# A change to a kernel

A Trainium2 kernel in Tile. Each change is traced through the code before it is run; then its result is given, and at the end why.

## The inputs

The reference program's inputs, by name, type and shape:

~~~text
x: float32 [2, 512, 256]
ctx_1024: float32 [2, 1024, 256]
mask_BxS2_if0: int32 [2, 1024]
g_xattn: float32 [4]
g_ffn: float32 [4]
L0_xattn_Wk: float32 [256, 256]
L0_xattn_bk: float32 [256]
L0_xattn_Wv: float32 [256, 256]
L0_xattn_bv: float32 [256]
L0_xattn_Wq: float32 [256, 256]
L0_xattn_bq: float32 [256]
L0_xattn_Woff: float32 [80, 256]
L0_xattn_boff: float32 [80]
L0_xattn_Wo: float32 [256, 256]
L0_xattn_bo: float32 [256]
L0_ffn_rhs: float32 [256, 256]
L1_xattn_Wq: float32 [16, 256, 8]
L1_xattn_Wk: float32 [16, 256, 8]
L1_xattn_Wv: float32 [16, 256, 8]
L1_xattn_Wo: float32 [128, 256]
L1_ffn_Wg: float32 [256, 8]
L1_ffn_bg: float32 [8]
L1_ffn_W1: float32 [8, 256, 1024]
L1_ffn_W2: float32 [8, 1024, 256]
L2_xattn_Wq: float32 [256, 256]
L2_xattn_bq: float32 [256]
L2_xattn_Wk: float32 [256, 256]
L2_xattn_bk: float32 [256]
L2_xattn_Wv: float32 [256, 256]
L2_xattn_bv: float32 [256]
L2_xattn_Wo: float32 [256, 256]
L2_xattn_bo: float32 [256]
L2_ffn_w1_w: float32 [1024, 256]
L2_ffn_w1_s: float32 [1024]
L2_ffn_w2_w: float32 [1024, 256]
L2_ffn_w2_s: float32 [1024]
L2_ffn_h1_w: float32 [1024, 1024]
L2_ffn_h1_s: float32 [1024]
L2_ffn_h2_w: float32 [1024, 1024]
L2_ffn_h2_s: float32 [1024]
L2_ffn_w3_w: float32 [256, 1024]
L2_ffn_w3_s: float32 [256]
L3_xattn_Wq: float32 [256, 32]
L3_xattn_bq: float32 [32]
L3_xattn_Wk: float32 [256, 32]
L3_xattn_bk: float32 [32]
L3_xattn_Wv: float32 [256, 32]
L3_xattn_bv: float32 [32]
L3_xattn_Wo: float32 [32, 256]
L3_xattn_bo: float32 [256]
L3_ffn_W_r: float32 [256, 256]
L3_ffn_W_k: float32 [256, 256]
L3_ffn_W_v: float32 [256, 256]
L3_ffn_mu_r: float32 [256]
L3_ffn_mu_k: float32 [256]
~~~

## The kernel

This version passes the check below. Parts that the changes do not touch are left out, as marked.

~~~python
from contextlib import ExitStack
import numpy as np
import concourse.bacc as bacc
import concourse.bass as bass
import concourse.tile as tile
from concourse import mybir
from concourse.bass import ts
from concourse.bass_utils import run_bass_kernel_spmd
from concourse.masks import make_identity
from concourse._compat import with_exitstack
# ... lines 11 to 16 stand in the diff
P = 128
B, S, D = 2, 512, 256
M = 1024
T = B * S
NB = T // P
BPB = S // P
DC = D // P
NH0, NK, HD0 = 16, 5, 16
NSMP = NH0 * NK
HID = 1024
HC = HID // P
NE = 8
CAP = 192
HCAP = CAP // 2
LN_EPS = 1e-5
MAGIC = 12582912.0
ROWS = {
    "g": 8, "boff": 80, "bq0": 256, "bo0": 256, "bg": 8,
    "bo2": 256, "w3s": 256, "bo3": 256,
}
COLS = {
    "bk0": 2, "bv0": 2, "bq0": 2, "heads": 64, "bq2": 4, "bk2": 2, "bv2": 2, "bv3": 1, "bk3": 1, "w1s": 8, "w2s": 8, "h1s": 8, "h2s": 8,
    "bq3": 2, "mur": 2, "muk": 2, "ends": 28,
}
def _offsets(sizes):
    at, out = 0, {}
    for name, n in sizes.items():
        out[name] = slice(at, at + n)
        at += n
    return out, at
ROW_AT, NROW = _offsets(ROWS)
COL_AT, NCOL = _offsets(COLS)
def ts_(i, n):
    return slice(i * n, (i + 1) * n)
def _bc(ap, shape):
    return ap.broadcast_to(shape)
class _Net:
    def __init__(self, ctx: ExitStack, tc: tile.TileContext, d, out):
# ... lines 55 to 60 left out
        self.sm = pool("sm", 3)
        self.pss = pool("pss", 2, space=bass.MemoryType.PSUM)
        self.ps1 = pool("ps1", 4, space=bass.MemoryType.PSUM)
        self.dram = pool("dram", 1, space=bass.MemoryType.DRAM)
        self.flip = 0
    def after_layer_0(self):
        self.big = self.ctx.enter_context(self.tc.tile_pool(name="big", bufs=1))
    def wide(self, name):
        return lambda shape: self.big.tile(shape, F32, tag="wide", name=name, bufs=4)
    def copy(self, out, in_):
        self.flip ^= 1
        if self.flip:
            self.nc.scalar.copy(out, in_)
        else:
            self.nc.vector.tensor_copy(out, in_)
    def row(self, name):
        return self.rows[:, ROW_AT[name]]
    def col(self, name):
        return self.cols[:, COL_AT[name]]
    def weight(self, name, k, n, pool, tag, **kw):
        w = pool.tile([P, k // P, n], F32, tag=tag, name=f"w_{name}", **kw)
        self.nc.sync.dma_start(w, self.d[name].rearrange("(c p) n -> p c n", p=P))
        return w
    def setup(self):
# ... lines 85 to 94 left out
        self.ones = self.const.tile([P, P], F32, name="ones")
        nc.vector.memset(self.ones, 1.0)
        self.tg = self.const.tile([P, 8], F32, name="tg")
    def load_context(self, half, b):
        for dc in range(DC):
            at = b * M + half * S
            self.nc.sync.dma_start(
                self.ctxT[:, dc, b, ts(half, S)], self.d["ctxT"][ts(dc, P), at : at + S]
# ... lines 103 to 106 left out
    def statistics(self, blocks=range(NB), in_order=False):
        nc = self.nc
        stay = self.tc.keep_in_program_order if in_order else lambda i: i
        st = self.sm.tile([P, NB, 6], F32, tag="st", name="st")
        mv = self.sm.tile([P, NB, 2], F32, tag="mv", name="mv")
# ... lines 112 to 114 left out
        rs = self.sm.tile([P, NB], F32, tag="rs", name="rs")
# ... lines 116 to 122 left out
        nb = self.sm.tile([P, NB], F32, tag="nb", name="nb")
        at = slice(blocks.start, blocks.stop)
        nc.vector.scalar_tensor_tensor(
            nb[:, at], mean[:, at], -1.0, rs[:, at], ALU.mult, ALU.mult
        )
        return mean, rs, nb
    def normalized(self, n, stats, h=None):
        if h is None:
            h = self.wk.tile([P, D], F32, tag="h", name="h", bufs=2)
        if len(stats) == 2:
            mean, rs = stats
            self.nc.vector.tensor_scalar(
                h, self.x[:, n, :], mean[:, n : n + 1], rs[:, n : n + 1], ALU.subtract, ALU.mult
            )
        else:
            _, rs, nb = stats
            self.nc.scalar.activation(
                h, self.x[:, n, :], AF.Identity, bias=nb[:, n : n + 1], scale=rs[:, n : n + 1]
            )
        return h
    def norm_transposed(self, blocks=range(NB), hT=None, in_order=False):
        stats = self.statistics(blocks, in_order)
        if hT is None:
            hT = self.hp.tile([P, DC, T], F32, tag="hT", name="hT")
        for n2 in range(blocks.start // 2, blocks.stop // 2):
            tp = self.ps1.tile([P, DC, 2, P], F32, tag="one", name="tp")
            for k in range(2):
                h = self.normalized(2 * n2 + k, stats)
                for dc in range(DC):
                    self.nc.tensor.transpose(tp[:, dc, k, :], h[:, ts(dc, P)], self.ident)
            self.copy(hT[:, :, ts(n2, 2 * P)], tp.rearrange("p c k t -> p c (k t)"))
        return hT
    def gated(self, bias, gate):
        t = self.wk.tile([P, D], F32, tag="bias", name="bias", bufs=1)
        self.nc.gpsimd.tensor_scalar(t, bias, self.tg[:, gate : gate + 1], None, ALU.mult)
# ... lines 158 to 161 left out
    def residual(self, n, ps, gate):
        nc = self.nc
        nc.vector.scalar_tensor_tensor(
            self.x[:, n, :], ps, self.tg[:, gate : gate + 1], self.x[:, n, :], ALU.mult, ALU.add
        )
    def project_out(self, n, o, width, w, gate, bank, copy):
# ... lines 168 to 174 left out
        copy(oT[:cp, :ncc, :], tp[:cp, :ncc, :])
        ps = bank(D)
# ... lines 177 to 180 left out
        self.residual(n, ps, gate)
    def sampled_attention(self):
        nc, tc = self.nc, self.tc
        with ExitStack() as ctx:
            lp = ctx.enter_context(tc.tile_pool(name="l0", bufs=1))
            self.ctx0 = lp.tile([P, DC, T], F32, name="ctx0")
            bad = lp.tile([P, 1], I32, name="bad")
            ln = lp.tile([P, 4, B], F32, name="ln")
            hT = self.hp.tile([P, DC, T], F32, tag="hT", name="hT")
            with tc.tile_pool(name="l0w", bufs=1) as wp:
                wq, wo = self.window_attention(lp, wp, hT, ln, bad)
            flag = nc.values_load(bad[0:1, 0:1], min_val=0, max_val=1)
            with tc.If(flag != 0):
                self.gathered_attention(hT, wq, ln)
            for n in range(NB):
                ps = self.ps1.tile([P, D], F32, tag="one", name="pso0")
# ... lines 197 to 202 left out
    def lengths(self, ln, mi):
        nc = self.nc
        mf = self.sm.tile([P, B, M // P], F32, tag="mf", name="mf")
        self.tc.keep_in_program_order(nc.vector.tensor_copy(mf, mi))
        ms = self.sm.tile([P, B], F32, tag="ms", name="ms")
        nc.vector.tensor_reduce(ms, mf, AX.X, ALU.add)
        pm = self.ps1.tile([P, B], F32, tag="one", name="pm")
        nc.tensor.matmul(pm, lhsT=self.ones, rhs=ms, start=True, stop=True)
# ... lines 211 to 216 left out
    def positions(self, lp):
        NS = NB * NSMP
        ii = lp.tile([P, NS], I32, tag="pr", bufs=6, name="ii")
# ... lines 220 to 226 left out
    def projected(self, w, c, b, src, tag="one"):
        ps = self.ps1.tile([P, S], F32, tag="one", name="pkv")
        for dc in range(DC):
            self.nc.tensor.matmul(
                ps, lhsT=w[:, dc, ts(c, P)], rhs=src[dc], start=(dc == 0), stop=(dc == DC - 1)
            )
        return ps
    def window_attention(self, op, lp, hT, ln, bad):
# ... lines 235 to 237 left out
        wq = self.weight("wqT0", D, D, op, "wq")
        wk = self.weight("wkT0", D, D, lp, "wk")
# ... lines 240 to 242 left out
        woff = self.weight("woffT0", D, NSMP, lp, "woff")
        first = ROW_AT["boff"].stop
        nc.sync.dma_start(self.rows[:, :first], self.d["rows"][:first].partition_broadcast(P))
        mask = self.sm.tile([P, B, M // P], I32, tag="mi", name="mi")
        nc.sync.dma_start(mask, self.d["mask"].rearrange("b (p c) -> p b c", p=P))
        warm = self.sm.tile([P, 1], F32, tag="ms", name="warm")
        tc.keep_in_program_order(nc.scalar.activation(warm, self.ones[:, :1], AF.Sqrt))
        self.load_context(0, 1)
        wv = self.weight("wvT0", D, D, lp, "wv")
# ... lines 252 to 256 left out
        ends = self.col("ends").rearrange("p (c b n) -> p c b n", c=DC, b=B)
        rT = self.weight("rhsT", D, D, lp, "rhsT")
        context = self.context_1(lp)
        next(context)
        wo = self.weight("woT0", D, D, op, "wo")
        heads = self.col("heads").rearrange("p (c h) -> p c h", c=DC)
        KW = lp.tile([P, DC, B, 520], F32, name="KW")
        VW = lp.tile([P, DC, B, 520], F32, name="VW")
        def inside(to, w, bias, b, c):
            ps = self.projected(w, c, b, [self.ctxT[:, dc, b, :S] for dc in range(DC)])
            nc.scalar.activation(
                to[:, c, b, 5 : 5 + S], ps, AF.Identity, bias=self.col(bias)[:, c : c + 1]
            )
        def edges(to, w, bias):
            ps = self.ps1.tile([P, DC, B, 7], F32, tag="one", name="edge")
            for c in range(DC):
# ... lines 273 to 277 left out
                for at, n in ((0, 5), (5, 2)):
                    nc.scalar.activation(
                        to[:, c, :, at + (at > 0) * S : at + (at > 0) * S + n],
                        ps[:, c, :, at : at + n], AF.Identity,
                        bias=self.col(bias)[:, c : c + 1],
                    )
        qT = lp.tile([P, DC, T], F32, name="qT0")
        def query(b, c):
            ps = self.projected(wq, c, b, [hT[:, dc, ts(b, S)] for dc in range(DC)])
            nc.scalar.activation(
                qT[:, c, ts(b, S)], ps, AF.Identity, bias=self.col("bq0")[:, c : c + 1]
            )
        self.norm_transposed(range(BPB), hT, in_order=True)
# ... lines 291 to 295 left out
        self.norm_transposed(range(BPB, NB), hT, in_order=True)
        edges(KW, wk, "bk0")
        shift = lp.tile([P, 5], F32, name="shift")
        for j, c in enumerate((2.0, 1.0, 0.0, -1.0, 0.5)):
# ... lines 300 to 311 left out
        A = lp.tile([P, NB, W, NH0], F32, name="A")
        nc.gpsimd.memset(A[:, :, NK:, :], 0.0)
        def between(n):
            for _ in range(n):
                next(context, None)
        def scores(b, sT):
            ps = [self.ps1.tile([P, S], F32, tag="one", name=f"ps0{w4}") for w4 in range(2)]
            for c in range(DC):
                q2 = _bc(qT[:, c, ts(b, S)].unsqueeze(1), [P, 2, S])
                for w4 in range(2):
                    for w2 in range(2):
                        w = 4 * w4 + 2 * w2
                        k = KW[:, c, b, w : w + S]
                        two = bass.AP(
# ... lines 326 to 328 left out
                        nc.vector.tensor_tensor(pr, q2, two, ALU.mult)
                        for i in range(2):
                            r = 32 * (2 * w2 + i)
# ... lines 332 to 336 left out
            for w4 in range(2):
                nc.scalar.copy(sT[:, w4, :], ps[w4])
            yield
        def by_token(sT):
            s = self.pss.tile([P, BPB, 2, 4, 32], F32, tag="sc", name="s0")
# ... lines 342 to 348 left out
            tp = self.ps1.tile([P, BPB, P], F32, tag="one", name="tpA")
# ... lines 350 to 354 left out
        def values(b, pool_adds):
            n = 1 if pool_adds else 2
            acc, due = [], []
            def sums():
                c, odd, pvs = due.pop()
                if odd == 0:
                    acc.append(self.ps1.tile([P, S], F32, tag="one", name="acc"))
# ... lines 362 to 372 left out
                    pw = [self.pss.tile([P, 2, S], F32, tag="sc", name="pw0") for _ in range(2)]
# ... lines 374 to 434 left out
        ps = self.ps1.tile([P, B], F32, tag="one", name="pcnt")
        nc.tensor.matmul(ps, lhsT=self.ones, rhs=fine[:, :B], start=True, stop=True)
# ... lines 437 to 453 left out
    def near_locations(self, lp, b, qT, woff, ln, pos, bp, below, shift, hat, fine):
        nc = self.nc
        N5 = BPB * NSMP
        ps = self.ps1.tile([P, BPB, NSMP], F32, tag="one", name="poff")
# ... lines 458 to 468 left out
        at = slice(b * N5, (b + 1) * N5)
        scale = lambda to, fr: nc.vector.tensor_scalar(
# ... lines 471 to 495 left out
    def window_weights(self, lp, b, s, hat, A):
# ... lines 497 to 501 left out
        sc, t = new("sc0", N5), new("sc1", N5)
        sw = s.rearrange("p n a w h -> p n (a w) h")
        for j in range(4):
            to = sc if j == 0 else t
# ... lines 506 to 512 left out
        flat = [P, N5 // NK, NK]
        nc.vector.tensor_reduce(mx, by_head(sc), AX.X, ALU.max)
        nc.vector.tensor_tensor(by_head(sc), by_head(sc), _bc(mx.unsqueeze(2), flat), ALU.subtract)
        nc.scalar.activation(sc, sc, AF.Exp, scale=0.5 * HD0**-0.5)
# ... lines 517 to 522 left out
        for j in range(4):
            at = A[:, b * BPB : (b + 1) * BPB, j : j + NK, :].rearrange("p n w h -> p n h w")
# ... lines 525 to 531 left out
    def gathered_attention(self, hT, wq, ln):
        nc, tc = self.nc, self.tc
        with ExitStack() as ctx:
# ... lines 535 to 540 left out
            for b in range(B):
                for j in range(M // P):
                    ps = self.pss.tile([P, 2, 512], F32, tag="sc", name="pkv")
# ... lines 544 to 552 left out
                    kv = lp.tile([P, NH0, 2, 32], F32, tag="kv", bufs=2, name="kv")
# ... lines 554 to 568 left out
                ps = self.ps1.tile([P, D], F32, tag="one", name="pq")
# ... lines 570 to 576 left out
            HB = NH0 // 2
            HS = HB * NK
# ... lines 579 to 596 left out
                tp = self.ps1.tile([P, DC, P], F32, tag="one", name="tpg")
# ... lines 598 to 614 left out
            ps = self.ps1.tile([P, NSMP], F32, tag="one", name="poff")
# ... lines 616 to 658 left out
        for w, at in ((wa, 0.0), (wb, -1.0)):
# ... lines 660 to 672 left out
    def sampled_block(self, l2, g, wa, wb, q, o, HB, HS):
        nc = self.nc
        kv = l2.tile([P, HS, 32], F32, tag="kvi", name="kvi")
# ... lines 676 to 687 left out
        sc = self.sm.tile([P, HB, NK], F32, tag="sc0", name="sc0")
# ... lines 689 to 692 left out
        nc.scalar.activation(sc, sc, AF.Exp, scale=HD0**-0.5)
# ... lines 694 to 722 left out
        tp = self.ps1.tile([P, DC, D], BF16, tag="one", name="tpr")
# ... lines 724 to 729 left out
        ps = self.ps1.tile([P, D], F32, tag="one", name="prs")
# ... lines 731 to 745 left out
        nc.vector.tensor_reduce(la, h4, AX.X, ALU.max, apply_absolute_value=True)
        nc.vector.tensor_scalar(la, la, 1e-12, 1.0 / 127.0, ALU.max, ALU.mult)
        nc.vector.reciprocal(lr, la)
        tp = self.pss.tile([P, BPB, DC, P], BF16, tag="sc", name="tpq")
# ... lines 750 to 757 left out
        ps = self.pss.tile([P, BPB, D], F32, tag="sc", name="pi8")
# ... lines 759 to 787 left out
    def keys(self, name, w, c, n, HD, bias, staged):
        nc = self.nc
        heads = slice(c * P // HD, c * P // HD + n // HD)
        for b in range(B):
            for t in range(M // 512):
                ps = self.ps1.tile([P, 512], F32, tag="one", name="pk")
# ... lines 794 to 806 left out
                at = b * M + t * 512
# ... lines 808 to 812 left out
                ps = self.ps1.tile([P, n], F32, tag="one", name="pv")
# ... lines 814 to 825 left out
    def context_1(self, lp):
# ... lines 827 to 830 left out
        v1 = [lp.tile([P, 512], F32, name=f"v1st{k}") for k in range(2)]
# ... lines 832 to 836 left out
        def to(b, j, ps):
# ... lines 838 to 842 left out
            at = ts(b * (M // P) + j, P)
# ... lines 844 to 847 left out
    def context_2(self):
# ... lines 849 to 852 left out
        V = [self.big.tile([P, M // P, 512], F32, tag=f"v{b}", name=f"V{b}") for b in range(B)]
        own = [self.own_columns(v.rearrange("p j c -> p (j c)"), 16) for v in V]
        def to(b, j, ps):
# ... lines 856 to 862 left out
    def loaded_keys(self, name, H, HD):
        nc = self.nc
        KT = []
        for g in range(H // 4):
            k = self.wide("KT")([P, B, M])
            nc.gpsimd.memset(k, 0.0)
            for h in range(4):
                nc.sync.dma_start(
                    k[32 * h : 32 * h + HD + 1].rearrange("r b m -> r (b m)"),
                    self.kd[name][4 * g + h],
                )
            KT.append(k)
        return KT
    def loaded_values(self, name, H):
        V = []
        for b in range(B):
            v = self.big.tile([P, M // P, H * 32], F32, tag=f"v{b}", name=f"V{b}")
            self.nc.sync.dma_start(
                v, self.vd[name][ts(b, M)].rearrange("(j p) c -> p j c", p=P)
            )
            V.append(v)
        return V
    def attention(
        self, name, KT, V, H, HD, scale, gate, before, bq=None, bv=None, bo=None, aside=None
    ):
# ... lines 888 to 897 left out
        banks = [self.ps1.tile([P, S], F32, tag="one", name=f"bank{k}") for k in range(4)]
# ... lines 899 to 901 left out
        hT = self.hp.tile([P, DC, T], F32, tag="hT", name="hT")
# ... lines 903 to 951 left out
        nms = [
            self.sm.tile([P, BPB, 4, 32], F32, tag=f"nms{k}", name=f"nms{k}", bufs=1)
# ... lines 954 to 958 left out
        N = len(groups)
# ... lines 960 to 962 left out
        part, augmented, later, out = {}, {}, [], {}
        def largest(u, ring=False):
# ... lines 965 to 967 left out
            if s == 0:
                part[n] = self.sm.tile([P, BPB, 2, 4], F32, tag="part", name="part", bufs=2)
            if ring:
                sc = [bank(512), bank(512)]
            else:
                both = self.pss.tile([P, 2, 512], F32, tag="sc", name="scores")
                sc = [both[:, 0, :], both[:, 1, :]]
# ... lines 975 to 980 left out
            to = part[n][:, k, half, 2 * pair : 2 * pair + 2]
# ... lines 982 to 1010 left out
        def values(n, j, e, at_end):
# ... lines 1012 to 1018 left out
            if j == 0:
                part["oT"] = self.big.tile([P, S], F32, tag="avT", name="avT", bufs=2)
# ... lines 1021 to 1024 left out
                t = self.big.tile([P, S], F32, tag="avj", name="avj", bufs=2)
                nc.scalar.copy(t, po)
                nc.gpsimd.tensor_tensor(part["oT"], part["oT"], t, ALU.add)
        def divided(n):
            b, g = groups[n]
            oT = part["oT"]
            if g == 0:
                out[b] = self.big.tile([P, BPB, HV], F32, tag="o4", name="o4", bufs=2)
# ... lines 1033 to 1037 left out
            rc = self.sm.tile([P, BPB, 4], F32, tag="rc", name="rc", bufs=2)
# ... lines 1039 to 1047 left out
        def finished(b, k):
            copy = self.copy if b else nc.vector.tensor_copy
            self.project_out(b * BPB + k, out[b][:, k, :], HV, wo, gate, bank, copy)
# ... lines 1051 to 1057 left out
        def up_to(u, lead=False):
            nonlocal ahead
            while ahead < min(u, N * NU):
                largest(ahead, lead and ahead // 2 % 2 == 1)
                ahead += 1
                if ahead % NU == 0:
                    later.append([2, augment, ahead // NU - 1])
                yield
        for k, _ in enumerate(up_to(LEAD, True)):
            run_later()
            if k % 2:
                next(second, None)
# ... lines 1070 to 1076 left out
        for n in range(N):
            b, g = groups[n]
            for j in range(NU // 2):
                at_end = ahead >= N * NU
                if at_end and not started:
                    started = True
                    for k in range(BPB):
                        later.append([2 + 3 * k, finished, 0, k])
                e = self.big.tile([P, 4, S], F32, tag="e", name="e", bufs=4)
                if at_end:
                    run_later()
                    sT = {h: bank(S) for h in range(2)}
                    both = self.pss.tile([P, 2, S], F32, tag="sc", name="sT")
# ... lines 1090 to 1097 left out
                later.append([LAG, values, n, j, e, at_end])
            later.append([LAG + 2, divided, n])
            if b and g == G - 1:
                warm = self.sm.tile([P, 1], F32, tag="ms", name="warm")
                self.tc.keep_in_program_order(
                    nc.scalar.activation(warm, self.ones[:, :1], AF.Sqrt)
                )
                for k in range(BPB):
                    later.append([LAG + 3, finished, b, k])
        while later:
            run_later()
    def moe_ffn(self, gate):
        nc, d = self.nc, self.d
        wg = self.weight("wg", D, NE, self.sm, "wg", bufs=1)
        def load(e):
            w1 = self.wide("w1e")([P, DC, HID])
            nc.sync.dma_start(w1, d["W1"][e].rearrange("(c p) n -> p c n", p=P))
            w2 = self.wide("w2e")([P, HC, D])
            nc.sync.dma_start(w2, d["W2"][e].rearrange("(c p) n -> p c n", p=P))
            return w1, w2
        ws = {e: load(e) for e in range(2)}
        V, values, keys = self.context_2()
        for _ in range(3):
            next(values)
        stats = self.statistics()
        rows = self.big.tile([P, NB, D], F32, tag="q", name="rows_h")
        hT = self.hp.tile([P, DC, T], F32, tag="hT", name="hT")
        for n2 in range(NB // 2):
            tp = self.ps1.tile([P, DC, 2, P], F32, tag="one", name="tp")
            for k in range(2):
                n = 2 * n2 + k
                nc.vector.tensor_scalar(
                    rows[:, n, :], self.x[:, n, :], stats[0][:, n : n + 1], stats[1][:, n : n + 1],
                    ALU.subtract, ALU.mult,
# ... lines 1132 to 1134 left out
            self.copy(hT[:, :, ts(n2, 2 * P)], tp.rearrange("p c k t -> p c (k t)"))
        p, dest, some, many = self.gates(gate, hT, wg, values)
        sent = []
        for n in range(NB):
            sent.append(
# ... lines 1140 to 1146 left out
            for other in sent[:-1]:
                self.tc.declare_no_dep(sent[-1].ins, other.ins, reason="rows to different places")
        xes = {}
        def fetch(e, eng):
            xes[e] = self.big.tile([HCAP, 2, D], F32, tag="avT", name="xe", bufs=2)
# ... lines 1152 to 1166 left out
        flag = nc.values_load(many[0:1, 0:1], min_val=0, max_val=1)
        with self.tc.If(flag != 0):
            self.all_experts(hT, p)
        def arrive(e):
            xe = xes[e]
            tp = self.ps1.tile([P, DC, 2, HCAP], F32, tag="one", name="tpx")
# ... lines 1173 to 1178 left out
            self.copy(xeT, tp.rearrange("p c t s -> p c (t s)"))
            return xeT
        def hidden(xeT, w1):
            h1 = self.big.tile([P, HC, CAP], F32, tag="e", name="h1", bufs=4)
            for fp in range(HC // 4):
                ps = self.pss.tile([P, 2, 2, 256], F32, tag="sc", name="ph1")
                for k in range(4):
                    for dc in range(DC):
                        nc.tensor.matmul(
                            ps[:, k // 2, k % 2, :CAP], lhsT=w1[:, dc, ts(4 * fp + k, P)],
                            rhs=xeT[:, dc, :], start=(dc == 0), stop=(dc == DC - 1),
                        )
                for k2 in range(2):
                    to, fr = h1[:, 4 * fp + 2 * k2 : 4 * fp + 2 * k2 + 2, :], ps[:, k2, :, :CAP]
                    if k2:
                        nc.vector.tensor_scalar(to, fr, 0.0, None, ALU.max)
                    else:
                        nc.scalar.activation(to, fr, AF.Relu)
            return h1
        def leave(e, h1, w2):
            for t in range(2):
                ps = self.ps1.tile([HCAP, D], F32, tag="one", name="py")
                for fc in range(HC):
                    nc.tensor.matmul(
                        ps, lhsT=h1[:, fc, ts(t, HCAP)], rhs=w2[:, fc, :],
                        start=(fc == 0), stop=(fc == HC - 1),
                    )
                y = self.big.tile([HCAP, D], F32, tag="avj", name="ye", bufs=2)
                self.copy(y, ps)
                nc.scalar.dma_start(self.yg[e * CAP + t * HCAP : e * CAP + (t + 1) * HCAP], y)
        before = None
        for e in range(NE):
# ... lines 1211 to 1213 left out
            h1 = hidden(xeT, ws[e][0])
            if before is not None:
                leave(*before)
            before = (e, h1, ws[e][1])
            if e + 1 < NE and e + 1 not in ws:
                ws[e + 1] = load(e + 1)
        leave(*before)
        KT = self.loaded_keys("l2", 16, 16)
        def rest(blocks, bank):
            y = self.big.tile([P, BPB, D], F32, tag="e", name="yn", bufs=4)
            for k, n in enumerate(blocks):
# ... lines 1225 to 1230 left out
            for k, n in enumerate(blocks):
# ... lines 1232 to 1236 left out
        return KT, V, rest
    def gates(self, gate, hT, wg, other):
        nc = self.nc
        ps = self.ps1.tile([P, NB, NE], F32, tag="one", name="plg")
        for n in range(NB):
            for dc in range(DC):
                nc.tensor.matmul(
                    ps[:, n, :], lhsT=hT[:, dc, ts(n, P)], rhs=wg[:, dc, :],
                    start=(dc == 0), stop=(dc == DC - 1),
                )
        for _ in range(6):
            next(other)
        sh = [P, NB, NE]
        new = lambda k, shape, dt=F32: self.sm.tile(shape, dt, tag=f"gt{k}", name=f"gt{k}", bufs=1)
        p, r, q = new(0, sh), new(1, [P, NB]), new(2, sh)
        nc.vector.tensor_tensor(p, ps, _bc(self.row("bg").unsqueeze(1), sh), ALU.add)
        nc.vector.tensor_reduce(r, p, AX.X, ALU.max)
        nc.vector.tensor_tensor(p, p, _bc(r.unsqueeze(2), sh), ALU.subtract)
        nc.scalar.activation(p, p, AF.Exp)
        nc.vector.tensor_reduce(r, p, AX.X, ALU.add)
# ... lines 1257 to 1259 left out
        nc.vector.tensor_reduce(r, p, AX.X, ALU.max)
        nc.vector.tensor_tensor(q, p, _bc(r.unsqueeze(2), sh), ALU.is_equal)
        nc.vector.tensor_tensor(q, q, _bc(rk.unsqueeze(1), sh), ALU.mult)
        nc.vector.tensor_reduce(r, q, AX.X, ALU.max)
# ... lines 1264 to 1269 left out
        flat = lambda t: t.rearrange("p n e -> p (n e)")
        pr = self.ps1.tile([P, NB, NE], F32, tag="one", name="prk")
        nc.tensor.matmul(flat(pr), lhsT=self.upper, rhs=flat(q), start=True, stop=False)
        nc.tensor.matmul(flat(pr), lhsT=self.ones, rhs=flat(qc[:, :NB, :]), start=False, stop=True)
        pd = self.ps1.tile([P, NB + 1, NE], F32, tag="one", name="pd")
        nc.tensor.matmul(flat(pd[:, :NB, :]), lhsT=self.ones, rhs=flat(p), start=True, stop=True)
        nc.tensor.matmul(pd[:, NB, :], lhsT=self.ones, rhs=qc[:, NB, :], start=True, stop=True)
        for _ in range(2):
            next(other)
        t, own, home = new(6, sh), new(7, [P, NB]), new(8, [P, NB])
        nc.vector.tensor_tensor(t, q, pr, ALU.mult)
        nc.vector.tensor_reduce(own, t, AX.X, ALU.add)
        nc.vector.tensor_tensor(t, q, _bc(self.first.unsqueeze(1), sh), ALU.mult)
        nc.vector.tensor_reduce(home, t, AX.X, ALU.add)
        nc.vector.tensor_tensor(home, home, own, ALU.add)
        nc.vector.tensor_scalar(own, own, float(CAP), None, ALU.is_ge)
        t2, dest = new(9, [P, NB]), new(10, [P, NB], I32)
        nc.vector.tensor_tensor(t2, self.behind, home, ALU.subtract)
        nc.vector.tensor_tensor(t2, t2, own, ALU.mult)
        nc.vector.tensor_tensor(dest, home, t2, ALU.add)
        dn, some, mx = new(4, [P, NE]), new(11, [P, NB]), new(12, [P, 1])
        few, many = new(13, [P, 1]), new(14, [P, 1], I32)
        nc.vector.tensor_reduce(mx, pd[:, NB, :], AX.X, ALU.max)
        nc.vector.tensor_scalar(few, mx, float(CAP), None, ALU.is_le)
        nc.vector.tensor_scalar(many, mx, float(CAP), None, ALU.is_gt)
        nc.vector.tensor_reduce(dn, pd[:, :NB, :].rearrange("p n e -> p e n"), AX.X, ALU.add)
# ... lines 1296 to 1298 left out
        nc.vector.tensor_scalar(p, p, float(T), self.tg[:, gate : gate + 1], ALU.mult, ALU.mult)
        nc.vector.tensor_reduce(some, p, AX.X, ALU.add)
        nc.vector.tensor_scalar(some, some, few, None, ALU.mult)
        return p, dest, some, many
    def prepare_routing(self):
# ... lines 1304 to 1308 left out
        for to, k in ((self.xg[: NE * CAP], NE * CAP // P), (self.yg[NE * CAP :], T // P)):
            nc.sync.dma_start(
                to.rearrange("(k p) f -> p k f", p=P), _bc(zero.unsqueeze(1), [P, k, D])
# ... lines 1312 to 1316 left out
        for to, n, step, base, by in (
            (self.rank, NE, -1, NE, 0), (self.first, NE, CAP, 0, 0), (self.behind, NB, P, NE * CAP, 1)
        ):
            i = self.sm.tile([P, 8], I32, tag="ri", name="ri", bufs=1)
            nc.gpsimd.iota(i, pattern=[[step, n]], base=base, channel_multiplier=by)
            nc.vector.tensor_copy(to, i)
        self.upper = self.const.tile([P, P], F32, name="upper")
        nc.gpsimd.memset(self.upper, 1.0)
        nc.gpsimd.affine_select(
            out=self.upper, in_=self.upper, pattern=[[1, P]], compare_op=ALU.is_gt, fill=0.0,
            base=0, channel_multiplier=-1,
        )
    def all_experts(self, hT, p):
        nc, d = self.nc, self.d
        for e in range(NE):
            w1 = self.big.tile([P, DC, HID], F32, tag="e", name="w1a", bufs=4)
            nc.sync.dma_start(w1, d["W1"][e].rearrange("(c p) n -> p c n", p=P))
            w2 = self.big.tile([P, HC, D], F32, tag="e", name="w2a", bufs=4)
            nc.sync.dma_start(w2, d["W2"][e].rearrange("(c p) n -> p c n", p=P))
            for t in range(2):
                h1 = [
                    self.big.tile([P, HC // 2, 512], F32, tag="e", name=f"h1{k}", bufs=4)
                    for k in range(2)
                ]
                for fc in range(HC):
                    ps = self.ps1.tile([P, 512], F32, tag="one", name="ph1")
                    for dc in range(DC):
                        nc.tensor.matmul(
                            ps, lhsT=w1[:, dc, ts(fc, P)], rhs=hT[:, dc, ts(t, 512)],
                            start=(dc == 0), stop=(dc == DC - 1),
                        )
                    nc.scalar.activation(h1[fc // 4][:, fc % 4, :], ps, AF.Relu)
                for n in range(t * BPB, (t + 1) * BPB):
                    ps = self.ps1.tile([P, D], F32, tag="one", name="py")
                    for fc in range(HC):
                        nc.tensor.matmul(
                            ps, lhsT=h1[fc // 4][:, fc % 4, ts(n % BPB, P)], rhs=w2[:, fc, :],
                            start=(fc == 0), stop=(fc == HC - 1),
                        )
                    nc.vector.scalar_tensor_tensor(
# ... lines 1357 to 1433 stand in the diff
        wr = self.weight("wrT", D, D, self.big, "wide", bufs=4)
        wkk = self.weight("wkT", D, D, self.big, "wide", bufs=4)
        wv = self.weight("wvT", D, D, self.big, "wide", bufs=4)
        om = self.sm.tile([P, 2 * DC], F32, tag="om", name="om", bufs=1)
        self.tc.keep_in_program_order(
            nc.vector.tensor_scalar(om[:, :DC], self.col("mur"), -1.0, 1.0, ALU.mult, ALU.add)
        )
        nc.vector.tensor_scalar(om[:, DC:], self.col("muk"), -1.0, 1.0, ALU.mult, ALU.add)
        hT = self.norm_transposed()
        mixed = []
        for i, (mu, tag) in enumerate((("mur", "v0"), ("muk", "v1"))):
            m = self.big.tile([P, DC, B, S], F32, tag=tag, name=f"mix_{mu}")
            for dc in range(DC):
                h = hT[:, dc, :].rearrange("p (b s) -> p b s", b=B)
                nc.vector.memset(m[:, dc, :, 0:1], 0.0)
                nc.vector.tensor_scalar(
                    m[:, dc, :, 1:], h[:, :, : S - 1], om[:, i * DC + dc : i * DC + dc + 1], None,
                    ALU.mult,
                )
                nc.vector.scalar_tensor_tensor(
                    m[:, dc], h, self.col(mu)[:, dc : dc + 1], m[:, dc], ALU.mult, ALU.add
                )
            mixed.append(m.rearrange("p c b s -> p c (b s)"))
        xr, xk = mixed
        kT = self.big.tile([P, DC, T], F32, tag="q", name="kact")
        for ec in range(DC):
            ps = self.pss.tile([P, T], F32, tag="sc", name="pkm")
# ... lines 1461 to 1466 left out
            rl = self.big.tile([P, T], F32, tag="o4", name="rl", bufs=2)
            nc.scalar.activation(rl, ps, AF.Relu)
            nc.vector.tensor_tensor(kT[:, ec, :], rl, rl, ALU.mult)
        for n in range(NB):
            pr = self.ps1.tile([P, D], F32, tag="one", name="pr3")
            pv = self.ps1.tile([P, D], F32, tag="one", name="pv3")
            for ps, a, w in ((pr, xr, wr), (pv, kT, wv)):
                for dc in range(DC):
                    nc.tensor.matmul(
                        ps, lhsT=a[:, dc, ts(n, P)], rhs=w[:, dc, :],
                        start=(dc == 0), stop=(dc == DC - 1),
                    )
            sg = self.wk.tile([P, D], F32, tag="res", name="sg")
            nc.scalar.activation(sg, pr, AF.Sigmoid)
            nc.vector.tensor_tensor(sg, sg, pv, ALU.mult)
            self.residual(n, sg, gate)
            done(n)
    def run(self):
        ov = self.out.rearrange("(n p) f -> p n f", p=P)
        self.setup()
        self.sampled_attention()
        self.after_layer_0()
        kv = self.loaded_keys("l1", 16, 8), self.loaded_values("l1", 16)
        self.attention(
            "l1", *kv, 16, 8, D**-0.5, 1, lambda blocks, bank: self.int8_ffn(4, blocks),
            aside=self.prepare_routing,
# ... lines 1493 to 1500 stand in the diff
            7, lambda n: self.nc.sync.dma_start(ov[:, n, :], self.x[:, n, :])
        )
@with_exitstack
def flamingo_kernel(ctx: ExitStack, tc: tile.TileContext, d, out):
    _Net(ctx, tc, d, out).run()
def _by_32(w, heads):
    hd = w.shape[-1] // heads
    out = np.zeros((*w.shape[:-1], heads, 32), w.dtype)
    out[..., :hd] = w.reshape(*w.shape[:-1], heads, hd)
    return out.reshape(*w.shape[:-1], heads * 32)
def _layout(i):
    i = {k: np.asarray(v) for k, v in i.items()}
    by_head = lambda w: w.transpose(1, 0, 2).reshape(D, -1)
    pair = lambda k, v: np.stack(
        [k.reshape(*k.shape[:-1], 16, 16), v.reshape(*v.shape[:-1], 16, 16)], axis=-2
    ).reshape(*k.shape[:-1], 512)
    d = {
        "x": i["x"].reshape(T, D),
        "ctxT": i["ctx_1024"].transpose(2, 0, 1).reshape(D, B * M),
        "mask": i["mask_BxS2_if0"],
        "wkvT0": pair(i["L0_xattn_Wk"].T, i["L0_xattn_Wv"].T),
        "wkT0": i["L0_xattn_Wk"].T,
        "wvT0": i["L0_xattn_Wv"].T,
# ... lines 1524 to 1537 left out
        "w1T": i["L2_ffn_w1_w"].T,
        "w2T": i["L2_ffn_w2_w"].T,
        "h1T": i["L2_ffn_h1_w"].T,
        "h2T": i["L2_ffn_h2_w"].T,
# ... lines 1542 to 1546 left out
    for name, heads in (("l2", 16), ("l3", 8)):
# ... lines 1548 to 1557 left out
    cols = {
# ... lines 1559 to 1561 left out
        "w1s": i["L2_ffn_w1_s"], "w2s": i["L2_ffn_w2_s"],
        "h1s": i["L2_ffn_h1_s"], "h2s": i["L2_ffn_h2_s"],
# ... lines 1564 to 1570 left out
    at = [*range(M - 5, M), S, S + 1]
    ends = d["ctxT"].reshape(DC, P, B, M)[..., at]
# ... lines 1573 to 1594 left out
~~~

## The check

Each version is built for the chip and then run in the instruction-level simulator with its race detector on. The run must end, and the outputs must be finite and agree with the reference within bounds. A version can fail by a data race, a semaphore race, a deadlock, NaN or inf, wrong values, a read of memory that it has not written, or a refusal by the build. The simulator fills memory that was never written with NaN and refuses most reads of bytes that still belong to an earlier tile. Tile gives a tile its slot at its first write; tiles of one tag take their slots in the order in which the code first writes them, while other ready work may be reordered; a deadlock over slots is found when the kernel is built.

## Change 1, to the kernel above

~~~diff
--- before.py
+++ after.py
@@ -11,6 +11,7 @@
 F32 = mybir.dt.float32
 I32 = mybir.dt.int32
 BF16 = mybir.dt.bfloat16
+U16 = mybir.dt.uint16
 AF = mybir.ActivationFunctionType
 ALU = mybir.AluOpType
 AX = mybir.AxisListType
@@ -1357,77 +1358,153 @@
                         self.x[:, n, :], ps, p[:, n, e : e + 1], self.x[:, n, :],
                         ALU.mult, ALU.add,
                     )
-    def ternary_ffn(self, gate):
-        nc = self.nc
-        w1 = self.weight("w1T", D, HID, self.big, "wide", bufs=4)
-        w2 = self.weight("w2T", D, HID, self.big, "wide", bufs=4)
+    def ternary_ffn(self, gate, loads):
+        nc, d = self.nc, self.d
+        w12 = self.big.tile([P, 2, DC, HID], F32, tag="v0", name="w12")
+        for k in range(2):
+            nc.sync.dma_start(w12[:, k], d[f"w{k + 1}T"].rearrange("(c p) n -> p c n", p=P))
+        NW = 2 + 2 * HID // (2 * P)
+        low = self.sm.tile([P, NW], F32, tag="low", name="low", bufs=1)
+        seen = iter(range(NW))
+        def upper(w):
+            k = next(seen)
+            flat = w.rearrange("p c n -> p (c n)").bitcast(U16)
+            nc.vector.tensor_reduce(
+                low[:, k : k + 1], flat.rearrange("p (n two) -> p n two", two=2)[:, :, 0],
+                AX.X, ALU.max,
+            )
+            return w.bitcast(BF16).rearrange("p c (n two) -> p c n two", two=2)[:, :, :, 1]
+        def split(g, to, r):
+            hi, mid, lo = to
+            nc.scalar.copy(hi, g)
+            nc.vector.tensor_tensor(r, g, hi, ALU.subtract)
+            nc.scalar.copy(mid, r)
+            nc.vector.tensor_tensor(lo, r, mid, ALU.subtract)
         hT = self.norm_transposed()
-        def pairs(name):
-            t = [
-                self.big.tile([P, 2, T], F32, tag="e", name=f"{name}{k}", bufs=4)
-                for k in range(HC // 2)
-            ]
-            return lambda c, at: t[c // 2][:, c % 2, at]
-        def halves(name):
-            t = [self.big.tile([P, HC, 512], F32, tag=f"v{k}", name=f"{name}{k}") for k in range(2)]
-            return lambda c, at: t[at.start // 512][:, c, at.start % 512 : at.start % 512 + at.stop - at.start]
-        h1 = pairs("hid1")
+        parts = self.big.tile([P, 3, DC, T], BF16, tag="v1", name="hTs")
+        for n2 in range(NB // 2):
+            at = ts(n2, 2 * P)
+            r = self.big.tile([P, DC, 2 * P], F32, tag="avj", name="rest", bufs=2)
+            split(hT[:, :, at], [parts[:, i, :, at] for i in range(3)], r)
+        def stored(tags, name):
+            tiles = []
+            for i, part in enumerate(tags):
+                tiles.append([])
+                for k, (tag, bufs, n) in enumerate(part):
+                    t = self.big.tile([P, n, T], BF16, tag=tag, name=f"{name}{i}{k}", bufs=bufs)
+                    tiles[-1] += [t[:, c] for c in range(n)]
+            return lambda i, c, at: tiles[i][c][:, at]
+        e2 = [("e", 4, HC // 2)] * 2
+        h1 = stored((e2, e2, [("wide", 4, HC // 2)] * 2), "hid1")
+        def product(ps, w, oc, src, chunks):
+            for c in range(chunks):
+                for i in range(3):
+                    for t in range(2):
+                        nc.tensor.matmul(
+                            ps[:, ts(t, 512)], lhsT=w[:, c, ts(oc, P)], rhs=src(i, c, ts_(t, 512)),
+                            start=(c == 0 and i == 0), stop=(c == chunks - 1 and i == 2),
+                        )
+        def keep(dst, oc, at, make):
+            g = self.big.tile([P, 512], F32, tag="avT", name="g", bufs=2)
+            make(g)
+            r = self.big.tile([P, 512], F32, tag="avj", name="rest", bufs=2)
+            split(g, [dst(i, oc, at) for i in range(3)], r)
+        w1, w2 = upper(w12[:, 0]), upper(w12[:, 1])
         for oc in range(HC):
             pa = self.pss.tile([P, T], F32, tag="sc", name="pa")
             pb = self.pss.tile([P, T], F32, tag="sc", name="pb")
             for ps, w in ((pa, w1), (pb, w2)):
-                for dc in range(DC):
-                    for t in range(2):
-                        nc.tensor.matmul(
-                            ps[:, ts(t, 512)], lhsT=w[:, dc, ts(oc, P)], rhs=hT[:, dc, ts(t, 512)],
-                            start=(dc == 0), stop=(dc == DC - 1),
-                        )
+                product(ps, w, oc, lambda i, c, at: parts[:, i, c, at], DC)
             si = self.big.tile([P, T], F32, tag="o4", name="si", bufs=2)
             nc.scalar.activation(si, pa, AF.Silu, scale=self.col("w1s")[:, oc : oc + 1])
             for t in range(2):
-                nc.vector.scalar_tensor_tensor(
-                    h1(oc, ts_(t, 512)), pb[:, ts(t, 512)], self.col("w2s")[:, oc : oc + 1],
-                    si[:, ts(t, 512)], ALU.mult, ALU.mult,
-                )
-        h2 = halves("hid2")
-        self.gelu_layer("h1T", "h1s", h1, h2)
-        h3 = pairs("hid3")
-        self.gelu_layer("h2T", "h2s", h2, h3)
+                at = ts_(t, 512)
+                keep(h1, oc, at, lambda g: nc.vector.scalar_tensor_tensor(
+                    g, pb[:, at], self.col("w2s")[:, oc : oc + 1], si[:, at], ALU.mult, ALU.mult,
+                ))
+        OW = 2 * P
+        def gelu_layer(name, scale, src, done):
+            for og in range(HID // OW):
+                w = self.wide("wg_h")([P, HC, OW])
+                nc.sync.dma_start(w, d[name][:, ts(og, OW)].rearrange("(c p) n -> p c n", p=P))
+                w = upper(w)
+                for k in range(2):
+                    oc = 2 * og + k
+                    ps = self.pss.tile([P, T], F32, tag="sc", name="pg")
+                    product(ps, w, k, src, HC)
+                    for t in range(2):
+                        at = ts_(t, 512)
+                        done(oc, at, lambda g: nc.scalar.activation(
+                            g, ps[:, at], AF.Gelu, scale=self.col(scale)[:, oc : oc + 1]
+                        ))
+        h2 = stored(
+            ([("v0", 1, HC)], [("v1", 1, HC)], [("q", 1, HC // 2)] + [("o4", 2, HC // 4)] * 2), "hid2"
+        )
+        gelu_layer("h1T", "h1s", h1, lambda oc, at, make: keep(h2, oc, at, make))
+        h3 = [
+            self.big.tile([P, 2, T], F32, tag="e", name=f"hid3{k}", bufs=4) for k in range(HC // 2)
+        ]
+        gelu_layer("h2T", "h2s", h2, lambda oc, at, make: make(h3[oc // 2][:, oc % 2, at]))
+        most = self.sm.tile([P, 1], F32, tag="most", name="most", bufs=1)
+        nc.vector.tensor_reduce(most, low, AX.X, ALU.max)
+        sums = self.ps1.tile([P, 1], F32, tag="one", name="psl")
+        nc.tensor.matmul(sums, lhsT=self.ones, rhs=most, start=True, stop=True)
+        more = self.sm.tile([P, 1], I32, tag="more", name="more", bufs=1)
+        nc.vector.tensor_scalar(more, sums, 0.0, None, ALU.is_gt)
         w3 = self.weight("w3T", HID, D, self.big, "wide", bufs=4)
+        loaded = loads()
+        flag = nc.values_load(more[0:1, 0:1], min_val=0, max_val=1)
+        with self.tc.If(flag != 0):
+            self.any_weights(hT, h3)
         def rest(blocks, bank):
             for n in blocks:
                 ps = bank(D)
                 for c in range(HC):
                     nc.tensor.matmul(
-                        ps, lhsT=h3(c, ts_(n, P)), rhs=w3[:, c, :],
+                        ps, lhsT=h3[c // 2][:, c % 2, ts(n, P)], rhs=w3[:, c, :],
                         start=(c == 0), stop=(c == HC - 1),
                     )
                 t = self.wk.tile([P, D], F32, tag="res", name="tw3")
                 nc.vector.tensor_tensor(t, ps, self.row("w3s"), ALU.mult)
                 self.residual(n, t, gate)
                 yield
-        return rest
-    def gelu_layer(self, name, scale, src, dst):
-        nc = self.nc
-        OW = 2 * P
-        for og in range(HID // OW):
-            w = self.wide("wg_h")([P, HC, OW])
-            nc.sync.dma_start(
-                w, self.d[name][:, ts(og, OW)].rearrange("(c p) n -> p c n", p=P)
-            )
-            for k in range(2):
-                oc = 2 * og + k
-                ps = self.pss.tile([P, T], F32, tag="sc", name="pg")
-                for c in range(HC):
-                    for t in range(2):
-                        nc.tensor.matmul(
-                            ps[:, ts(t, 512)], lhsT=w[:, c, ts(k, P)], rhs=src(c, ts_(t, 512)),
-                            start=(c == 0), stop=(c == HC - 1),
-                        )
-                for t in range(2):
+        return loaded, rest
+    def any_weights(self, hT, h3):
+        nc, d = self.nc, self.d
+        N = 2 * P
+        def load(name, chunks, oc, tag):
+            w = self.big.tile([P, chunks, P], F32, tag=tag, name="wf", bufs=2)
+            nc.sync.dma_start(w, d[name][:, ts(oc, P)].rearrange("(c p) n -> p c n", p=P))
+            return w
+        def product(w, src, chunks):
+            ps = self.ps1.tile([P, N], F32, tag="one", name="pf")
+            for c in range(chunks):
+                nc.tensor.matmul(
+                    ps, lhsT=w[:, c, :], rhs=src(c), start=(c == 0), stop=(c == chunks - 1)
+                )
+            return ps
+        for k in range(T // N):
+            at = ts_(k, N)
+            f1 = self.wide("f1")([P, HC, N])
+            for oc in range(HC):
+                pa, pb = (
+                    product(load(f"w{i}T", DC, oc, "avT"), lambda c: hT[:, c, at], DC)
+                    for i in (1, 2)
+                )
+                si = self.big.tile([P, N], F32, tag="avj", name="sif", bufs=2)
+                nc.scalar.activation(si, pa, AF.Silu, scale=self.col("w1s")[:, oc : oc + 1])
+                nc.vector.scalar_tensor_tensor(
+                    f1[:, oc, :], pb, self.col("w2s")[:, oc : oc + 1], si, ALU.mult, ALU.mult
+                )
+            f2 = self.big.tile([P, HC, N], F32, tag="q", name="f2")
+            for name, scale, src, dst in (
+                ("h1T", "h1s", lambda c: f1[:, c, :], lambda oc: f2[:, oc, :]),
+                ("h2T", "h2s", lambda c: f2[:, c, :], lambda oc: h3[oc // 2][:, oc % 2, at]),
+            ):
+                for oc in range(HC):
+                    ps = product(load(name, HC, oc, "o4"), src, HC)
                     nc.scalar.activation(
-                        dst(oc, ts_(t, 512)), ps[:, ts(t, 512)], AF.Gelu,
-                        scale=self.col(scale)[:, oc : oc + 1],
+                        dst(oc), ps, AF.Gelu, scale=self.col(scale)[:, oc : oc + 1]
                     )
     def channel_mix_ffn(self, gate, done):
         nc = self.nc
@@ -1493,8 +1570,9 @@
         )
         *kv, rest = self.moe_ffn(5)
         self.attention("l2", *kv, 16, 16, 0.25, 2, rest, "bq2", "bv2", "bo2")
-        rest = self.ternary_ffn(6)
-        kv = self.loaded_keys("l3", 8, 4), self.loaded_values("l3", 8)
+        kv, rest = self.ternary_ffn(
+            6, lambda: (self.loaded_keys("l3", 8, 4), self.loaded_values("l3", 8))
+        )
         scale = float(np.float32(1.0) / np.sqrt(np.float32(32.0)))
         self.attention("l3", *kv, 8, 4, scale, 3, rest, "bq3", "bv3", "bo3")
         self.channel_mix_ffn(
~~~

### Trace

1. The diff in order.
- `U16` is added.
- `ternary_ffn` takes `loads`. `w12` goes in tag `v0`; `low`, `most` and `more` in `sm`; BF16 `parts` in `v1`.
- `stored` puts `h1` in `e` ×4 and `wide` ×2. `keep` uses `avT` and `avj`.
- Products are BF16 into `pss`. `gelu_layer` becomes a nested function. `h2` lies in `v0`, `v1`, `q` and `o4` ×2; F32 `h3` in `e` ×4.
- A flag is loaded, then `tc.If` runs `any_weights` with tags `wide`, `avT`, `avj`, `q`, `o4` and `one`.
- `run` passes the l3 key and value loads as a callback, called before the If.

2. Do the new tiles fit their slots?
- `w12` is 2·2·1024·4 = 16 KiB; context_2's V in `v0` is 8·512·4 = 16 KiB.
- `parts` is 3·2·1024·2 = 12 KiB in `v1`, which also holds 16 KiB. Each `h2` tile there is 8·1024·2 = 16 KiB.
- `h1` tiles are 4·1024·2 = 8 KiB; `e` holds [4, 512] F32, also 8 KiB, and `wide` holds [2, 1024] F32, 8 KiB.
- `q` gets 8 KiB against `rows_h` at 8 KiB. The `o4` pieces are 4 KiB, as `si` is. `g` and `rest` are 2 KiB, the size of `avT` and `avj`.
- Only about 48 bytes plus padding are new in `sm`. The total cannot be formed from the printed lines, and the growth is small.

3. Does `low` get every column? NW = 2 + 2048 // 256 = 10. `upper` is called twice on `w12`, then four times in each gelu layer: 2 + 4 + 4 = 10. Columns 0 to 9 are all written before `tensor_reduce(most, low, ...)`, and `iter(range(NW))` is not exhausted early.

4. Is the 16-bit view right? `w12[:, 0]` is [P, 2, 1024], contiguous, flattened to 2048 words and viewed as 4096 U16. Index 0 of each pair is the low half in little-endian order, and index 1 of the BF16 view is the upper half. A ternary value ±1 or 0 has a zero low half, so the upper half is the exact weight. The reduction converts U16 to fp32, exact below 2^24, and writes an F32 column, so no low-precision accumulator arises.

5. Is an lhsT of step 2 BF16, starting 2 bytes in, legal? The Trainium skill's SBUF page asks only that an operand start at a multiple of its element size, so 2 bytes suffices. Both operands are BF16 and the output is F32 PSUM. Partitions come from dim 0. This closes for the hardware; whether `bitcast` accepts the change of size in the builder is not shown by a printed line.

6. Does the split keep fp32 accuracy? `hi` is BF16 of g, `r = g - hi` is F32, `mid` is BF16 of r, and `lo = r - mid`. Three 8-bit significands cover 24 bits. `product` sums all three parts in F32 for each chunk, with exact weights, so the values agree with an F32 product to about F32 rounding.

7. Accumulation flags. For c=0, i=0, t=0 and t=1 `start` is true; each t addresses its own 512 F32 columns, hence its own bank. Middle trips such as c=1, i=1 have neither flag. The last is c=chunks-1, i=2, with `stop`. The second start is in the other bank, so it does not clear the first group's bits. The pool needs 2·2 banks for `sc` and 4 for `one`, unchanged at 8.

8. Slot order in `e`. `h1` takes hi0, mid0 at oc=0 and hi1, mid1 at oc=4: four slots. `h3` is first written in the second gelu layer, when layer one's products have already read `h1`. The four `h3` tiles then occupy all of `e` until `rest` in l3.
Could attention's `e` tiles wait on `rest` for ever? The removed `pairs("hid3")` also held all four `e` slots until the same generator ran, so this demand is identical and no new cycle enters.

9. Slot order in `wide`, 4 slots. First writes are lo0 (oc=0), lo1 (oc=4), then wg_h 0 to 3. With lo0 and lo1 live, wg_h 0 and 1 take the other two; wg_h 2 waits for wg_h 0's reduction and matmuls, none of which needs a later weight. After layer one lo0 and lo1 go. Then come four h2T weights, `w3`, and l3's KT, which is 8 // 4 = 2 tiles. `w3` + KT0 + KT1 = 3 leaves one slot for `f1`; each of the four `f1` tiles is dead before the next k. This closes with exactly one slot to spare.

10. Tags `v0`, `v1`, `q`, `o4`. `h2` first writes follow, in code order, the last read of `w12` and `parts` at oc=7, and the last `si`. `h1T` reads only `h1` and `wide`, so no read of `w12` remains outstanding behind it. The V loads in `loads()` follow the last `src` read of `h2`. In the If, `f2` takes `q` and `wf` takes `o4` after `h2` is dead. `f2` is one slot, and the next k rewrites it after h2T has read it.

11. Does every `h2` index exist? Part 2 gives 4 from `q`, then 2 and 2 from `o4`: eight. At c=7 the tile is the second `o4`, row 1. Each row is written in both 512 halves by `keep` before layer two reads it.

12. The lambdas. `make(g)` runs inside `keep`, and `make(h3...)` inside `done`, before `oc`, `at` or `ps` change. In `any_weights`, `lambda c: hT[:, c, at]` is consumed during unpacking. No late binding escapes.

13. The flag and If. `more` is written from `sums`, the ones product, as I32 by `is_gt`, the form `many` already has; VectorE may read PSUM. Row 0 is loaded. For ternary weights it is 0 and the body is skipped; otherwise the body rewrites `h3` from F32 weights, all 8 oc and 4·256 columns. `hT` stays live until the If, and attention's `hT` is first written after it in code. Tile's tracked accesses order `h3` writes, the If and `rest`.

14. Engine legality. `nc.scalar.copy` to BF16 writes SBUF, and `tensor_tensor` mixes F32 and BF16 inputs in SBUF at partition 0. `scalar_tensor_tensor` in `keep` has one PSUM input, `pb`; `si` is in SBUF. No GpSimd instruction touches PSUM.

15. Weighing. No fault followed from a step. The riskiest accesses are the strided BF16 view of the weights, closed by element alignment and the exact upper halves, and the `wide` tag at the If, closed by `w3` + two KT + one `f1` = 4. Remaining doubt lies in unseen builder checks on `bitcast` and in the unformed SBUF total. The forecast is that the version passes.

Verdict before the run: it passes the check (chance of passing: 82 in 100).

### Result

The version deadlocked.

~~~text
DeadlockException: Deadlock detected!
Tile mix_mur_13073 (needed by I-13074, InstMemset from kernel.py::1525) is waiting for a slot of tag 'v0' of pool 'big' (bufs=1); all of that tag's slots are held by V0_10737.
Tile mix_muk_13080 (needed by I-13081, InstMemset from kernel.py::1525) is waiting for a slot of tag 'v1' of pool 'big' (bufs=1); all of that tag's slots are held by V1_10739.
Tile f1_10756 (needed by I-10755, BassTileConditionalBlock from kernel.py::1457) is waiting for a slot of tag 'wide' of pool 'big' (bufs=4); only 3 of that tag's slots are held (by KT_10725, KT_10731, w_w3T_10723), but this control-flow block can't start until as many are free as its body uses.
If the tiles on a line above must be live at the same time, raise bufs= for their tag or give some of them another tag.
  line 1669, in kernel: with tile.TileContext(nc) as tc:
~~~

## Trying a fix

Step 9 of the trace reached this place but counted wrongly. The third line names `f1` in tag `wide`: KT_10725, KT_10731 and w_w3T_10723 hold three of four slots, and the block starts only when as many are free as its body uses. Step 9 allowed one slot, taking each `f1` to be dead before the next `k`. But `f1 = self.wide("f1")([P, HC, N])` stands inside `for k in range(T // N)`, T // N = 4, so the body makes four tiles and likely takes more than one slot. The three holders are released only by attention l3 and `rest`, which need `h3` after the If. The lines on `mix_mur` and `mix_muk`, waiting for V0_10737 and V1_10739, follow from that. The body must need one `wide` slot. One `f1` made before the loop gives that and keeps `w3` and the early loads before the If, as the change intends.

~~~diff
--- before.py
+++ after.py
@@ -1484,7 +1484,7 @@
                 )
             return ps
+        f1 = self.wide("f1")([P, HC, N])
         for k in range(T // N):
             at = ts_(k, N)
-            f1 = self.wide("f1")([P, HC, N])
             for oc in range(HC):
                 pa, pb = (
~~~

One `f1` tile makes the body's need in `wide` one slot, and 3 + 1 = 4. Each trip rewrites all eight rows of `f1` after the previous trip's h1T products, which Tile orders by its tracked accesses. No space is added. `q` has one slot, and the `avT`, `avj`, `o4` and `one` tiles of the body come before those of attention l3. A second scheduling limit or a numeric fault could still have been hidden. Chance of passing: 86 in 100.

The patched version passed the check.

The pass confirms that one `f1` tile lets the block start beside `w3` and the two KT tiles. The fault is cured, and the loads stay ahead of the If. The trips of `any_weights` now share one `f1`, so an overlap between them is given up. With ternary weights the flag is 0, by step 13, so the pass says little of the body's values. The patched version was not run on a chip.

## Why change 1 failed

The rule comes from the message: where the tiles that hold a tag's slots are not used in the body, as here in `wide`, a control-flow block starts only when as many slots of the tag are free as its body uses. With `f1` made in the loop the body used more than one slot of `wide`: one free slot was refused, and one free slot was enough with a single `f1`. How many slots the loop used, up to the four of the tag, is not shown.

The earlier `ternary_ffn` had no If, and no printed block under a `tc.If` took tiles of `wide` while `w3` or a KT tile held a slot there.

On a chip. The build stops while the instructions are being ordered, so no program exists and nothing reaches a chip.

The trace in hindsight. Step 9 went wrong. It counted the holders correctly, "`w3` + KT0 + KT1 = 3", then closed on "each of the four `f1` tiles is dead before the next k". That assumed that the block's entry asks only for the slots that recycling leaves in use at one time, as in straight code. The three slots held and the four `f1` tiles in the body were never compared with the four slots as one claim made at the block's entry.

`tc.If` is scheduled as a discrete unit, which was reason to ask what the body needs before it starts. Step 13 treated the If only as ordered accesses and left out its slots.

Step 15 repeats the sum "`w3` + two KT + one `f1` = 4", which became true only of the patched version. Its doubt about whether the builder accepts `bitcast` is answered by the pass.

To carry over. When a change adds a `tc.If` in Tile, count for each tag the tiles that its body creates over all loop trips, up to `bufs`, and check whether so many slots are free while tiles loaded before the block and read after it still hold theirs. That count is an upper limit on the need: where it does not fit, the build may refuse the block, as it did here.
